# A change to a kernel

A Trainium2 kernel in raw Bass. Each change is traced through the code before it is run; then its result is given, and at the end why.

## The inputs

The reference program's inputs, by name, type and shape:

~~~text
x: float32 [4, 1024, 256]
ctx_1024: float32 [4, 77, 256]
L0_ffn_gate_w: float32 [16, 256]
L0_ffn_gate_b: float32 [16]
L0_ffn_We1: float32 [16, 256, 128]
L0_ffn_be1: float32 [16, 128]
L0_ffn_We2: float32 [16, 128, 256]
L0_ffn_be2: float32 [16, 256]
L0_ffn_We3: float32 [16, 256, 128]
L0_ffn_be3: float32 [16, 128]
L0_ffn_ws1: float32 [256, 256]
L0_ffn_bs1: float32 [256]
L0_ffn_ws2: float32 [256, 256]
L0_ffn_bs2: float32 [256]
L0_ffn_ws3: float32 [256, 256]
L0_ffn_bs3: float32 [256]
~~~

## The kernel

This version passes the check below. Parts that the changes do not touch are left out, as marked.

~~~python
import concourse.bass as bass
from concourse import mybir
ALU = mybir.AluOpType
ACT = mybir.ActivationFunctionType
AX = mybir.AxisListType
# ... lines 6 to 11 stand in the diff
CTX = 77
KC = D // P
CH = S // QUAD
# ... lines 15 to 17 left out
NT = (CTX + LANES - 1) // 2
# ... lines 19 to 21 left out
BACK = 64
PICK = 7
KR = BACK + NT
RUN = CH * (CTX + 1)
SEG = CH * (NT + LANES)
TILES = B * S // P
TOK = B * S
E = 16
G = 4
I = 128
MS = 2
# ... lines 33 to 39 stand in the diff
PW = 3 * B * XW // PICK
DUMP = 2 * TOK
# ... lines 42 to 45 left out
GT = 8
LAG = 2
# ... lines 48 to 50 left out
def build(nc, x, ctx, gate_w, gate_b, we1, be1, we2, be2, we3, be3, ws1, bs1, ws2, bs2, ws3, bs3, out):
# ... lines 52 to 54 left out
        return nc.alloc_psum_tensor(name, shape, dt)
    def sem(name):
# ... lines 57 to 67 stand in the diff
    def place(name, shape, dt=F32, at=None):
        cursor = top if at is None else at
        off = cursor[0]
        cursor[0] = off + size(shape, dt)
        assert cursor[0] <= nc.sbuf_usable_end, (name, cursor[0])
        return nc.alloc_sbuf_tensor_at(name, shape, dt, offset=off)
    ident = place("ident", [P, P])
# ... lines 75 to 77 left out
    sm = place("sm", [P, 10, CH])
# ... lines 79 to 87 left out
    xk = place("xk", [P, TILES, XW])
    w13_at = top[0]
    w13 = place("w13", [P, KC, E, WD])
    w2_at = top[0]
    w2 = place("w2", [P, E, WD])
    cost = place("cost", [P, CTX, CH], at=[w2_at])
    sw1 = place("sw1", [P, KC, MS * I])
    sw3 = place("sw3", [P, KC, MS * I])
    sw2 = place("sw2", [P, MS, D])
    sb1 = place("sb1", [P, MS])
# ... lines 98 to 104 stand in the diff
    ids = place("ids", [P, TILES])
    slot = place("slot", [P, 2, TILES], I32)
    wt = place("wt", [P, 2, TILES])
    etab = place("etab", [P, SLOT_TILES], I32)
    first_row = place("first_row", [P, E])
    lanes = place("lanes", [P, 8])
    landed = place("landed", [P, 8], I32)
    fill_row = place("fill_row", [P, E], I32)
    idx = place("idx", [P, 8], I32)
# ... lines 114 to 117 left out
    ctx_mean = place("ctx_mean", [CTX, B])
    low = top[0]
# ... lines 120 to 126 stand in the diff
    split_row = (split_at - r_at) // (4 * W)
    M = place("M", [P, NT, W])
    cst = place("cst", [P, NT, W])
    f_at = top[0]
    F = place("F", [P, NT, W])
    v_at = top[0]
    V = place("V", [P, NT + 1, W], BF16)
    A = place("A", [P, NT + 1, W], BF16)
    raw_at = top[0]
    raw = place("raw", [P, 2, NT, CH])
    xT = place("xT", [P, 2, KC, 4, P])
# ... lines 138 to 146 stand in the diff
    pick = place("pick", [CTX, KR], BF16, at=[pick_at])
    assert pick_at + size([CTX, KR], BF16) <= raw_at
    inv = place("inv", [P, CTX, CH], at=[f_at])
    rest = place("rest", [P, CTX, CH], at=[m_at])
    cursor = [low]
# ... lines 152 to 175 left out
    mask = place("mask", [P, 2, NT, CH], BF16, at=[r_at])
    maskU = place("maskU", [P, KR, CH], BF16, at=[raw_at])
    maskT = place("maskT", [KR, TILES, P], BF16, at=[m_at])
    cursor = [low]
# ... lines 180 to 183 left out
    gs, gk, gp = (place(n, [P, GT, G], at=cursor) for n in ("gs", "gk", "gp"))
# ... lines 185 to 211 stand in the diff
    silu_at = cursor[0]
    silu = place("silu", [P, 2, MS, 512], at=cursor)
    assert cursor[0] <= front_end, (cursor[0], front_end)
# ... lines 215 to 222 stand in the diff
    back = [place(f"back{g}", [P, 4, 2, D], at=cursor) for g in range(2)]
    assert cursor[0] <= prev_at
    back += [place("back2", [P, 4, 2, D], at=[low]), place("back3", [P, 4, 2, D], at=[r_at])]
    assert low + size([P, 4, 2, D], F32) <= r_at
    cursor = [w13_at]
    back += [place(f"back{g}", [P, 4, 2, D], at=cursor) for g in range(4, 8)]
    psT = [[ps(f"psT{h}{c}", [P, 4, P]) for c in range(KC)] for h in range(2)]
    psD = [ps(f"psD{h}", [P, 4, P]) for h in range(2)]
    psC = [ps(f"psC{i}", [P, 512]) for i in range(2)]
    psA = [psC[c][:, 0:B * CTX] for c in range(KC)]
    psM = psD[1][:, :, :].rearrange("p a b -> p (a b)")[:, 0:B * CTX]
    psS = psC[0][:, 384:384 + CTX]
    psG = psC[0][:, 464:464 + E]
    psW = psD[0][:, 0, 0:KC * E].rearrange("p (c e) -> p c e", c=KC)
    psQ = psC[1][0:CTX, 0:B * E].rearrange("i (b e) -> i b e", b=B)
    psL = psD[0][:, :, :].rearrange("p a b -> p (a b)").rearrange("p (t e) -> p t e", e=E)
# ... lines 239 to 245 stand in the diff
    def ys(u):
        return (ys_near, ys_far)[u % 8 // 4][:, u % 4, :]
    spare = psD[0][:, :, :].rearrange("p a b -> p (a b)")
# ... lines 249 to 258 left out
    def live(i, c):
        return not isinstance(i, int) or 0 <= 8 * i + c < SLOT_TILES
    def head(i, c):
        return isinstance(i, int) and 8 * i + c < 0
# ... lines 263 to 329 left out
    biases_loaded = sem("biases_loaded")
    expert_weights_loaded = sem("expert_weights_loaded")
    filled = sem("filled")
    fill_ready = sem("fill_ready")
# ... lines 334 to 347 left out
    ids_staged = sem("ids_staged")
# ... lines 349 to 364 left out
    x_gated = sem("x_gated")
# ... lines 366 to 378 stand in the diff
    silu_done = sem("silu_done")
# ... lines 380 to 385 left out
    etab_ready = sem("etab_ready")
    shared_small = sem("shared_small")
    tail_in = [sem(f"tail_in{i}") for i in range(8)]
# ... lines 389 to 394 stand in the diff
    passed = sem("passed")
# ... lines 396 to 400 left out
    def ends_out(b, lo, hi):
        at = PAD + b * (QUAD * RUN - PAD) + CH * lo
        dst = bass.AP(tensor=cost_skew.tensor, offset=at, ap=[[RUN, QUAD], [HALF + 2 * PAD * b, 2], [1, (hi - lo) * CH]])
# ... lines 404 to 427 left out
        return bass.AP(tensor=t, offset=lo * CH, ap=[[CTX * CH, P], [(CTX - hi - lo) * CH, 2], [1, (hi - lo) * CH]])
    with nc.Block() as block:
        @block.sync
        def _(sp):
            sp.dma_start(ctx_sb[:, :, :], ctx.rearrange("b i d -> i b d")).then_inc(ctx_loaded, 16)
            for g in range(4):
                sp.dma_start(xk[:, 8 * g:8 * g + 8, 0:D], x_rows[:, 8 * g:8 * g + 8, :]).then_inc(x_loaded[g], 16)
# ... lines 435 to 468 left out
            sp.dma_start(gb[:, :], gate_b.partition_broadcast(P)).then_inc(shared_small, 16)
# ... lines 470 to 476 stand in the diff
                sp.dma_start(mask_skew[:, :, lo:hi, :].rearrange("p s t k -> p s (t k)"),
                             mask[:, :, lo:hi, :].rearrange("p s t k -> p s (t k)")).then_inc(mask_out, 16)
                for rows in MASK_READS:
                    if rows[0] == lo:
                        sp.wait_ge(mask_out, 16 * (part + 1))
                        for h in range(2 if lo else 1):
                            for b in range(B):
                                sp.dma_start(*mask_rows(b, h, *rows)).then_inc(mask_in, 16)
            sp_row = [sp.alloc_register(f"sp_row{u}") for u in range(8)]
            sp.wait_ge(fill_rows_ready, 1)
# ... lines 487 to 502 stand in the diff
            sp.wait_ge(spare_filled, 16 * SPARE_TILES)
            sp.wait_ge(filled, 16 * E)
            sp.wait_ge(scattered[0], 32 * (GT - LAG) * (TILES // GT))
            sp.wait_ge(scattered[1], 32 * LAG * (TILES // GT))
            for u in range(8):
                load_slots(0, u)
            with sp.Fori(1, SLOT_TILES // 8) as i:
# ... lines 510 to 520 left out
            sp.wait_ge(h_ready, 2 * EARLY)
            for g in range(4):
                load_results(g)
            sp.wait_ge(y_done, SLOT_TILES)
            for g in range(4, 8):
                load_results(g)
            for g in range(7):
                sp.wait_ge(combined, g + 1)
                sp.dma_start(out_rows[:, 4 * g:4 * g + 4, :], xk[:, 4 * g:4 * g + 4, 0:D]).then_inc(out_done, 16)
            for j in range(2):
                sp.wait_ge(z_used, 2 * 7 + j + 1)
                sp.dma_start(out_rows[:, 28 + 2 * j:30 + 2 * j, :], xk[:, 28 + 2 * j:30 + 2 * j, 0:D]).then_inc(out_done, 16)
            for u in range(8):
                sp.wait_ge(res_out[u], 16 * len(range(u, SLOT_TILES, 8)))
            sp.wait_ge(out_done, 16 * 9)
        @block.gpsimd
        def _(pool):
            pool.memset(zeros[:, :], 0.0).then_inc(zeros_ready, 1)
            pool.memset(ident[:, :], 0.0).then_inc(pool_step, 1)
            pool.memset(ones[:, :], 1.0)
            pool.memset(eps[:, :], EPS)
            pool.memset(tiny[:, :], 1e-30).then_inc(fill_ready, 1)
            pool.memset(mean_w[:, :], 1.0 / D).then_inc(const_ready, 1)
            pool.wait_ge(pool_step, 1)
            pool.affine_select(out=ident[:, :], in_=ident[:, :], compare_op=ALU.not_equal, fill=1.0, base=0,
                               pattern=[[-1, P]], channel_multiplier=1).then_inc(const_ready, 1)
# ... lines 547 to 551 left out
            pool.affine_select(out=before[:, :], in_=before[:, :], compare_op=ALU.is_gt, fill=0.0, base=0,
                               pattern=[[1, P]], channel_multiplier=-1).then_inc(const_ready, 1)
            pool.affine_select(out=low_e[:, :, :], in_=low_e[:, :, :], compare_op=ALU.is_gt, fill=0.0, base=0,
                               pattern=[[1, G], [-1, G]], channel_multiplier=0).then_inc(const_ready, 1)
# ... lines 556 to 559 left out
            pool.iota(first_row[:, :], [[RG, E]], base=0, channel_multiplier=0,
                      allow_small_or_imprecise_dtypes=True).then_inc(const_ready, 1)
            for n, (lo, each) in enumerate(((0, TOK // (P // 2)), (P // 2, P // (P // 2)))):
                pool.wait_ge(const_ready, 7 + n)
                pool.iota(base_e[lo:lo + P // 2, :], [[each, E]], base=0, channel_multiplier=0,
                          allow_small_or_imprecise_dtypes=True).then_inc(const_ready, 1)
            pool.wait_ge(const_ready, 9)
            pool.iota(ids[:, :], [[2, TILES]], base=0, channel_multiplier=2 * TILES,
# ... lines 568 to 575 stand in the diff
            pool.tensor_copy(ctx_rest[:, :, :], ctx_sb[:, :, :])
            pool.tensor_copy(ctx_split[:, 0, :, 0:D], ctx_sb[:, :, :]).then_inc(split_step, 1)
# ... lines 578 to 588 left out
            for lo, hi, base, step in ((0, BACK, 0, -1), (BACK, KR, 1 - CTX, 1)):
                pool.affine_select(out=pick[:, lo:hi], in_=pick[:, lo:hi], compare_op=ALU.not_equal, fill=1.0, base=base,
                                   pattern=[[step, hi - lo]], channel_multiplier=1).then_inc(pick_ready, 1)
# ... lines 592 to 607 left out
            pool.iota(tile_no[:, :], [[1, SLOT_TILES]], base=0, channel_multiplier=0,
                      allow_small_or_imprecise_dtypes=True).then_inc(tables_ready, 1)
            pool.wait_ge(tables_ready, 1)
            pool.iota(tile_row[:, :], [[P, SLOT_TILES]], base=0, channel_multiplier=1,
                      allow_small_or_imprecise_dtypes=True).then_inc(tables_ready, 1)
            gathered_by = {1: 15, 2: 17, 3: 18, 5: 20, 14: 23, 16: 25, 17: 26, 21: 28, 30: 30, 31: 31, 32: 32}
            turned_by = {6: 5, 8: 6, 10: 7, 12: 8, 22: 9, 23: 10, 25: 11, 27: 12, 36: 13, 38: 14, 39: 15, 41: 16}
            ranked_by = {13: 2, 29: 3, 43: 4}
            h_by = {9: 1, 28: 4, 42: 6, 47: 7, 48: 8, 54: 9, 56: 10, 62: 11}
            z_by = {19: 1, 34: 3, 35: 4, 50: 5, 51: 6, 58: 7, 60: 8}
# ... lines 618 to 624 stand in the diff
                        pool.wait_ge(gathered, gathered_by[k])
# ... lines 626 to 629 left out
                    if k in h_by:
                        pool.wait_ge(h_ready, h_by[k])
# ... lines 632 to 639 stand in the diff
                    ins = pool.tensor_scalar(diag[:, w, u, :], ident[:, :], wt[:, w, TILES - 4 + u:TILES - 3 + u], None,
                                             ALU.mult)
            ins.then_inc(diag_ready, 1)
            def send(i, u):
                pool.wait_ge(y_read, 8 * i + u + 1)
                if not isinstance(i, int) or 8 * i + u + 4 <= SLOT_TILES:
                    pool.wait_ge(h_done, 8 * i + u + 4)
# ... lines 647 to 657 left out
        def _(act):
# ... lines 659 to 661 left out
            for c in range(KC):
                act.activation(ctxT[:, c, :, :].rearrange("p b i -> p (b i)"), psA[c], ACT.Copy,
                               scale=2.0).then_inc(ctxT_ready, 1)
# ... lines 665 to 674 left out
            def inverse_std(h):
                s = slice(CH // 2 * h, CH // 2 * (h + 1))
                act.wait_ge(var_ready, h + 1)
                act.activation(sm[:, 3, s], sm[:, 2, s], ACT.Ln).then_inc(log_ready, 1)
                act.wait_ge(log_ready, h + 1)
                act.activation(sm[:, 1, s], sm[:, 3, s], ACT.Exp, scale=-0.5).then_inc(std_ready, 1)
            def scaled(n):
                act.wait_ge(dist_ready, n + 1)
                act.wait_ge(norm_ready, n // 4 + 1)
                for k in range(4 * n, 4 * n + 4):
                    ins = act.activation(cost[:, :, k], psD[n % 2][:, k % 4, 0:CTX], ACT.Identity,
                                         scale=sm[:, 1, k:k + 1], bias=sm[:, 9, k:k + 1])
# ... lines 687 to 689 left out
            act.activation(gwT[:, :, :], psW, ACT.Copy).then_inc(gate_ready, 1)
            copy_turned(1)
            act.wait_ge(aa_spread, 1)
            act.activation(aa_row[:, :], psS, ACT.Copy).then_inc(row_ready, 1)
# ... lines 694 to 701 left out
            for part in range(len(PARTS)):
# ... lines 703 to 707 left out
                act.activation(r, c, ACT.Ln, bias=tiny[:, :]).then_inc(logged, 1)
                act.wait_ge(logged, part + 1)
                act.activation(r, r, ACT.Exp, scale=-0.5).then_inc(inverted, 1)
            def skewed(part):
                lo, hi = PARTS[part]
                act.wait_ge(cost_in[part], 32)
                act.activation(cst[:, lo:hi, 1:W].rearrange("p t (s k) -> p t s k", s=2),
                               raw[:, :, lo:hi, :].rearrange("p s t k -> p t s k"), ACT.Copy).then_inc(cst_ready, 1)
# ... lines 716 to 722 left out
            def mean_rows(lo, hi):
                for T in range(lo, hi):
                    if T >= 2:
                        act.wait_ge(x_mean_step, T - 1)
                    act.activation(psC[0][:, T % 2 * D:T % 2 * D + D], xk[:, T, 0:D], ACT.Copy, scale=-1.0 / D,
                                   accum_out=xk[:, T, XM:XW]).then_inc(x_mean_step, 1)
# ... lines 729 to 736 left out
            act.activation(ctx_sb[:, :, 0:E], psQ, ACT.Copy, scale=-0.5).then_inc(ctx_gate_read, 1)
# ... lines 738 to 742 left out
            for n in range(PICK):
                act.wait_ge(ctx_picked, n + 1)
                act.activation(ctx_parts[:, :, :, :].rearrange("r s b d -> r (s b d)")[:, PW * n:PW * n + PW],
                               psC[n % 2][0:KR, 0:PW], ACT.Copy).then_inc(picks_copied, 1)
# ... lines 747 to 751 left out
            act.activation(xk[:, :, D:XM], psL, ACT.Copy).then_inc(x_gate_ready, 1)
# ... lines 753 to 755 left out
            act.activation(minus[:, :], ident[:, :], ACT.Copy, scale=-1.0).then_inc(minus_ready, 1)
            act.activation(bs2_rows[0:1, :], bs2b[0:1, :], ACT.Copy)
            act.activation(bs2_part[:, 0, :], bs2b[:, :], ACT.Copy).then_inc(bs2_step, 1)
            act.wait_ge(bs2_left, 1)
            act.activation(bs2_rows[QUAD:QUAD + 1, :], psB[QUAD:QUAD + 1, :], ACT.Copy)
            act.activation(bs2_part[:, 1, :], psB, ACT.Copy).then_inc(bs2_step, 1)
            act.wait_ge(bs2_left, 2)
            act.activation(bs2_rows[2 * QUAD:2 * QUAD + 1, :], psB[2 * QUAD:2 * QUAD + 1, :],
                           ACT.Copy).then_inc(bs2_split, 1)
# ... lines 765 to 767 left out
            def mask_turns(g):
                act.wait_ge(mask_turned, g + 1)
                act.activation(maskT[:, GT * g + 4:GT * g + 8, :].rearrange("i t p -> i (t p)"),
# ... lines 771 to 777 stand in the diff
                act.activation(x2T[:, n // 2, :, lo:lo + 2 * P],
# ... lines 779 to 786 stand in the diff
            def shared_silu_half(g, m):
                act.wait_ge(h_ready, 2 * g + m + 1)
                if g >= 2:
                    act.wait_ge(z_ready, 2 * (g if g == 6 else g - 1))
                act.activation(silu[:, silu_half(g), m, :], psT[m][0][:, :, :].rearrange("p a b -> p (a b)"), ACT.Silu,
                               bias=sb1[:, m:m + 1]).then_inc(silu_ready, 1)
            def squares(*Ts):
                for T in Ts:
# ... lines 795 to 799 left out
                    act.activation(square[:, T % 2, :], xk[:, T, 0:D], ACT.Square, bias=xk[:, T, XM:XW],
                                   accum_out=sm[:, 2, T:T + 1]).then_inc(squared2, 1)
# ... lines 802 to 805 left out
            for g in range(TILES // GT):
# ... lines 807 to 809 left out
                act.activation(sm[:, 3, s], sm[:, 2, s], ACT.Ln, scale=1.0 / D, bias=eps[:, :]).then_inc(log2_ready, 1)
                act.wait_ge(log2_ready, g + 1)
                act.activation(sm[:, 1, s], sm[:, 3, s], ACT.Exp, scale=-0.5).then_inc(std2_ready, 1)
                squares(n, n + 1)
                exponentials(g)
                for pair in range(GT // 2):
# ... lines 816 to 824 stand in the diff
                else:
# ... lines 826 to 836 left out
            def act_step_of(i, c):
                q = 8 * i + c
                if live(i, c + 2):
# ... lines 840 to 842 left out
                    if not head(i, c - 2):
# ... lines 844 to 852 stand in the diff
                    if not head(i, c - 2):
                        act.wait_ge(gated, q - 1)
                    act.activation(sg[:, c % 2, :], psH[c % 4][:, 0:P], ACT.Silu,
                                   bias=w13f[:, bass.ds(e + D, 1)]).then_inc(silu_done, 1)
            act.wait_ge(etab_ready, 1)
            act.wait_ge(expert_weights_loaded, 112)
            pipeline(act, act_step_of)
            def scale_rows(g, *ws):
                act.wait_ge(tail_in[g], 16)
                for w in ws:
                    for T in range(4 * g, 4 * g + 4):
                        ins = act.activation(back[g][:, T % 4, w, :], back[g][:, T % 4, w, :], ACT.Copy,
                                             scale=wt[:, w, T:T + 1])
# ... lines 866 to 871 left out
            for u in range(4, 8):
                act.wait_ge(res_out[u], 16 * len(range(u, SLOT_TILES, 8)))
# ... lines 874 to 879 left out
        def _(pe):
            pe.wait_ge(const_ready, 2)
            pe.wait_ge(ctx_loaded, 16)
            for c in range(KC):
                for b in range(B):
                    mm = pe.transpose(psC[c][:, b * CTX:(b + 1) * CTX], ctx_sb[:, b, c * P:(c + 1) * P],
                                      ident[0:CTX, 0:CTX])
            mm.then_inc(ctx_turned, 1)
            pe.wait_ge(weights_loaded, 16)
            for c in range(KC):
                mm = pe.transpose(psW[:, c, :], gw[:, c * P:(c + 1) * P], ident[0:E, 0:E])
            mm.then_inc(gate_turned, 1)
            def centre():
                pe.wait_ge(ctxT_ready, KC)
                for c in range(KC):
                    mm = pe.matmul(psM, mean_w[:, :], ctxT[:, c, :, :].rearrange("p b i -> p (b i)"),
                                   start=(c == 0), stop=(c == KC - 1))
                mm.then_inc(mean_spread, 1)
                pe.wait_ge(squares_ready, KC)
                for b in range(B):
                    for c in range(KC):
                        mm = pe.matmul(psS[QUAD * b:QUAD * b + QUAD, :], ones[:, :], ctx_sq[:, c, b, :],
                                       start=(c == 0), stop=(c == KC - 1))
                mm.then_inc(aa_spread, 1)
# ... lines 904 to 907 left out
            def turn(n):
# ... lines 909 to 912 left out
                for c in range(KC):
                    for k in range(4):
                        mm = pe.transpose(psT[h][c][:, k, :], xk[:, 4 * n + k, c * P:(c + 1) * P], ident[:, :])
                mm.then_inc(turned, 1)
            def distances(n):
# ... lines 918 to 924 left out
                for k in range(4):
                    for b in range(B):
                        for c in range(KC):
                            mm = pe.matmul(psD[h][QUAD * b:QUAD * b + QUAD, k, 0:CTX],
                                           xT[:, h, c, k, QUAD * b:QUAD * b + QUAD], ctxT[:, c, b, :],
                                           start=(c == 0), stop=(c == KC - 1))
                mm.then_inc(dist_ready, 1)
# ... lines 932 to 939 left out
            for c in range(KC):
                mm = pe.matmul(psG, mean_w[:, :], gwT[:, c, :], start=(c == 0), stop=(c == KC - 1))
            mm.then_inc(gate_mean, 1)
            pe.wait_ge(gate_centred, 1)
            for b in range(B):
                for c in range(KC):
                    mm = pe.matmul(psQ[:, b, :], ctxT[:, c, b, :], gwT[:, c, :], start=(c == 0), stop=(c == KC - 1))
            mm.then_inc(ctx_gated, 1)
            def turn_nat(n):
                if n >= 2:
                    pe.wait_ge(nat_copied, n - 1)
                for c in range(KC):
                    for k in range(4):
                        mm = pe.transpose(psT[n % 2][c][:, k, :], xk[:, 4 * n + k, c * P:(c + 1) * P], ident[:, :])
                mm.then_inc(nat_turned, 1)
            def gate(n):
                pe.wait_ge(nat_copied, n + 1)
                for k in range(4):
                    for c in range(KC):
                        mm = pe.matmul(psL[:, 4 * n + k, :], xT[:, n % 2, c, k, :], gwT[:, c, :],
                                       start=(c == 0), stop=(c == KC - 1))
                mm.then_inc(x_gated, 1)
# ... lines 962 to 995 left out
            def turn_mask(T):
                dst = turned_bank(T // GT, T % GT // 4)[:, T % 4 * P:(T % 4 + 1) * P]
                pe.transpose(dst[0:BACK, :], maskU[:, 0:BACK, T], identb[:, :])
                mm = pe.transpose(dst[BACK:KR, :], maskU[:, BACK:KR, CH - 1 - T], identb[:, :])
                if T % GT == GT - 1:
                    mm.then_inc(mask_turned, 1)
            for T in range(2 * GT):
                turn_mask(T)
            def gather(T):
# ... lines 1005 to 1014 left out
                for part in range(3):
                    for b in range(B):
                        mm = pe.matmul(bank[QUAD * b:QUAD * b + QUAD, :], maskT[:, T, QUAD * b:QUAD * b + QUAD],
# ... lines 1018 to 1029 stand in the diff
                out_ = psR[:, GT * g:GT * g + GT, :]
                pe.matmul(out_, before[:, :], ohb[:, GT * g:GT * g + GT, :], start=True, stop=False)
                pe.matmul(out_, onesb[:, :], base_e[:, :].unsqueeze(1).to_broadcast([P, GT, E]), start=False, stop=False)
                if g:
                    pe.matmul(out_, onesb[:, :], prevb[:, g, :].unsqueeze(1).to_broadcast([P, GT, E]),
                              start=False, stop=False)
                for t in range(GT - 1):
                    later = GT - 1 - t
                    mm = pe.matmul(psR[:, GT * g + t + 1:GT * g + GT, :], onesb[:, :],
                                   ohb[:, GT * g + t, :].unsqueeze(1).to_broadcast([P, later, E]),
                                   start=False, stop=(t == GT - 2))
                mm.then_inc(ranked, 1)
            def shared_h_part(g, m, w):
# ... lines 1043 to 1051 left out
                for c in range(KC):
                    mm = pe.matmul(psT[m][w][:, :, :].rearrange("p a b -> p (a b)"),
                                   (sw1, sw3)[w][:, c, m * P:(m + 1) * P], x2T[:, g, c, :],
                                   start=(c == 0), stop=(c == KC - 1))
                if w:
                    mm.then_inc(h_ready, 1)
# ... lines 1058 to 1060 left out
            def shared_z_tile(g, j, u):
# ... lines 1062 to 1071 left out
                for m in range(MS):
                    mm = pe.matmul(z, silu[:, silu_half(g), m, (2 * j + u) * P:(2 * j + u + 1) * P], sw2[:, m, :],
                                   start=False, stop=(g < 7 and m == MS - 1))
                if g == 7:
# ... lines 1076 to 1078 left out
                    for w in range(2):
                        mm = pe.matmul(z, diag[:, w, 2 * j + u, :], back[7][:, 2 * j + u, w, :],
                                       start=False, stop=(w == 1))
                if u:
                    mm.then_inc(z_ready, 1)
# ... lines 1084 to 1131 left out
            pe.matmul(psN, onesb[:, :], prevb[:, TILES // GT, :], start=True, stop=True).then_inc(counted, 1)
            pe.wait_ge(x2T_ready, TILES // 2)
            warm_up(4, psD[0])
# ... lines 1135 to 1137 left out
                shared_z(g - 1)
# ... lines 1139 to 1154 stand in the diff
                        pe.wait_ge(gated, q - 3)
# ... lines 1156 to 1162 stand in the diff
                if live(i, c - 2):
                    e = expert(pe, pe_expert, c - 2)
                    pe.wait_ge(gated, q - 1)
                    if not head(i, c - 4):
                        pe.wait_ge(y_read, q - 3)
                    pe.matmul(psY[c % 2], hgT[:, (c - 2) % 4, :], w2f[:, bass.ds(e, D)],
                              start=True, stop=True).then_inc(y_done, 1)
            pe.wait_ge(etab_ready, 1)
# ... lines 1171 to 1175 left out
            pe.wait_ge(y_read, SLOT_TILES)
# ... lines 1177 to 1182 left out
        def _(dve):
# ... lines 1184 to 1193 left out
            def variance(s, ready):
# ... lines 1195 to 1200 left out
                dve.tensor_scalar(sm[:, 2, s], sm[:, 6, s], 1.0 / D, EPS, ALU.mult, ALU.add).then_inc(ready, 1)
# ... lines 1202 to 1214 left out
            def norms(h):
# ... lines 1216 to 1220 left out
                dve.tensor_tensor(sm[:, 9, s], sm[:, 6, s], t, ALU.mult).then_inc(norm_ready, 1)
# ... lines 1222 to 1229 left out
            dve.tensor_copy(identb[:, :], ident[:, :]).then_inc(parts_ready, 1)
# ... lines 1231 to 1404 left out
            def take(*Ts):
                for T in Ts:
# ... lines 1407 to 1409 left out
                    dve.tensor_tensor(xk[:, T, :], gather_bank(T), xk[:, T, :], ALU.add).then_inc(x2_ready, 1)
# ... lines 1411 to 1419 left out
            def shared_add(g):
                for j in range(2):
                    n = 2 * g + j
                    dve.wait_ge(z_ready, n + 1)
                    pair = xk[:, 2 * n:2 * n + 2, 0:D]
# ... lines 1425 to 1488 left out
            def place_rows(g):
# ... lines 1490 to 1492 left out
                link(dve.tensor_tensor(prod_s[:, :, :, :], psR[:, s, :].unsqueeze(1).to_broadcast(two), oh[:, :, s, :],
                                       ALU.mult))
# ... lines 1495 to 1501 stand in the diff
            dve.wait_ge(x_gate_ready, 1)
# ... lines 1503 to 1506 left out
            for g in range(TILES // GT):
# ... lines 1508 to 1516 left out
                dve.tensor_tensor(sm[:, 4, s], xk[:, s, XM], sm[:, 1, s], ALU.mult).then_inc(norm2_ready, 1)
# ... lines 1518 to 1548 left out
            dve.tensor_scalar(jump[:, :], te[:, :], -float(P), float(RG), ALU.mult, ALU.add)
            link(dve.tensor_tensor_scan(tend[:, :], one_e[:, :], te[:, :], 0.0, ALU.mult, ALU.add))
# ... lines 1551 to 1556 stand in the diff
            shared_act_half(TILES // GT - 1, 0)
            link(dve.tensor_reduce(tmp[:, 0:SLOT_TILES], passed_e[:, :, :], AX.X, ALU.add))
            shared_act_half(TILES // GT - 1, 1)
            dve.tensor_scalar(etab[:, :], tmp[:, 0:SLOT_TILES], float(E - 1), float(WD), ALU.min, ALU.mult)
# ... lines 1561 to 1567 stand in the diff
            for g in range(TILES // GT, EARLY + AHEAD):
                shared_act_half(g, 0)
# ... lines 1570 to 1572 left out
            def dve_step_of(i, c):
                q = 8 * i + c
                if live(i, c - 3):
# ... lines 1576 to 1580 left out
                    dve.tensor_tensor(ys(r), psY[r % 2], b2f[:, bass.ds(e, D)],
                                      ALU.add).then_inc(y_read, 1)
                if live(i, c + 2):
# ... lines 1584 to 1586 left out
                    if not head(i, c - 2):
                        dve.wait_ge(h_done, q - 1)
# ... lines 1589 to 1599 stand in the diff
                        dve.wait_ge(y_done, q - 3)
                    dve.scalar_tensor_tensor(out=hgT[:, c % 4, :], in0=psH[c % 4][:, P:2 * P],
                                             scalar=w13f[:, bass.ds(e + D + 1, 1)], in1=sg[:, c % 2, :],
                                             op0=ALU.add, op1=ALU.mult).then_inc(gated, 1)
            dve.wait_ge(biases_loaded, 16)
            dve.wait_ge(expert_weights_loaded, 112)
            pipeline(dve, dve_step_of)
            whole = (1, 2, 3, 4)
            parts_of = (0, 2, 4, 6, 8, 9, 10)
            def combine(g, w):
                rows = xk[:, 4 * g:4 * g + 4, 0:D]
                if g in whole or (g and w):
                    dve.wait_ge(scaled_rows, parts_of[g] - 1 + w)
                    ins = dve.tensor_tensor(rows, back[g][:, :, w, :], rows, ALU.add)
# ... lines 1614 to 1623 left out
            def shared_add_half(g, j):
                n = 2 * g + j
                dve.wait_ge(z_ready, n + 1)
                pair = xk[:, 2 * n:2 * n + 2, 0:D]
# ... lines 1628 to 1670 left out
~~~

## The check

Each version is built for the chip and then run in the instruction-level simulator with its race detector on. The run must end, and the outputs must be finite and agree with the reference within bounds. A version can fail by a data race, a semaphore race, a deadlock, NaN or inf, wrong values, a read of memory that it has not written, or a refusal by the build. The simulator fills memory that was never written with NaN and refuses most reads of bytes that still belong to an earlier tile.

## Change 1, to the kernel above

~~~diff
--- before.py
+++ after.py
@@ -6,6 +6,7 @@
 F32 = mybir.dt.float32
 BF16 = mybir.dt.bfloat16
 I32 = mybir.dt.int32
+U16 = mybir.dt.uint16
 P = 128
 QUAD = 32
 B, S, D = 4, 1024, 256
@@ -33,7 +34,8 @@
 SLOT_TILES = (2 * TOK + E * (P - 1)) // P
 SPARE_TILES = 16
 RG = TOK + P
-ROW = D + 2
+HALF_ROW = D + 16
+ROW = HALF_ROW
 WD = D + 2
 XW = D + E + 1
 XM = D + E
@@ -57,11 +59,12 @@
         return nc.alloc_semaphore(name)
     cost_skew = nc.dram_tensor("cost_skew", (2 * P * RUN + 4 * LANES * CH,), F32, kind="Internal").ap()
     mask_skew = nc.dram_tensor("mask_skew", (P, 2, NT + LANES, CH), BF16, kind="Internal").ap()
-    slot_rows = nc.dram_tensor("slot_rows", (E * RG + SPARE_TILES * P, ROW), F32, kind="Internal").ap()
+    slot_rows = nc.dram_tensor("slot_rows", (2 * (E * RG + SPARE_TILES * P), HALF_ROW), U16, kind="Internal").ap()
     results = nc.dram_tensor("results", (DUMP, D), F32, kind="Internal").ap()
+    slot_pairs = slot_rows.rearrange("(s h) q -> s (h q)", h=2)
     top = [(nc.sbuf_base + 63) // 64 * 64]
     def size(shape, dt):
-        n = 2 if dt is BF16 else 4
+        n = 2 if dt in (BF16, U16) else 4
         for k in shape[1:]:
             n *= k
         return (n + 31) // 32 * 32
@@ -98,7 +101,7 @@
     sb3 = place("sb3", [P, MS])
     gwT = place("gwT", [P, KC, E])
     gb = place("gb", [P, E])
-    fill = place("fill", [P, ROW])
+    fill = place("fill", [P, 2 * HALF_ROW], U16)
     before = place("before", [P, P], BF16)
     onesb = place("onesb", [P, P], BF16)
     base_e = place("base_e", [P, E], BF16)
@@ -120,7 +123,7 @@
     ends = place("ends", [P, 2, NT, CH])
     r_at = top[0]
     R = place("R", [P, NT + 1, W])
-    top[0] = r_at + 13504
+    top[0] = r_at + 12224
     m_at = top[0]
     split_at = m_at - size([CTX, 3, B, XW], BF16)
     ctx_split = place("ctx_split", [CTX, 3, B, XW], BF16, at=[split_at])
@@ -138,9 +141,9 @@
     ctx_sb = place("ctx_sb", [CTX, B, D])
     ctx_rest = place("ctx_rest", [CTX, B, D])
     ctxT = place("ctxT", [P, KC, B, CTX])
-    top[0] = max(top[0], m_at + 82336)
+    aa_row = place("aa_row", [P, CTX])
+    top[0] = max(top[0], m_at + 83968)
     front_end = top[0]
-    aa_row = place("aa_row", [P, CTX])
     ctx_parts = place("ctx_parts", [KR, 3, B, XW], BF16)
     root = place("root", [P, CTX, CH], at=[v_at])
     pick_at = v_at + size([P, CTX, CH], F32)
@@ -185,27 +188,30 @@
     r1, r2 = (place(n, [P, GT], at=cursor) for n in ("r1", "r2"))
     slotf = place("slotf", [P, 2, GT], at=cursor)
     te, tend, one_e, jump = (place(n, [P, E], at=cursor) for n in ("te", "tend", "one_e", "jump"))
+    tile_no = place("tile_no", [P, SLOT_TILES], at=cursor)
+    tile_row = place("tile_row", [P, SLOT_TILES], at=cursor)
+    rowtab = place("rowtab", [P, SLOT_TILES], I32, at=cursor)
+    rowf = place("rowf", [P, SLOT_TILES], at=cursor)
+    prevb = place("prevb", [P, TILES // GT + 1, E], BF16, at=cursor)
     assert cursor[0] <= r_at
     jumps = place("jumps", [P, SLOT_TILES, E], at=[low])
     cursor = [r_at]
     prod_s, prod_w = (place(n, [P, 2, GT, E], at=cursor) for n in ("prod_s", "prod_w"))
+    norm_at = cursor[0]
     passed_e = place("passed_e", [P, SLOT_TILES, E], at=cursor)
+    norm = place("norm", [P, 4, D], at=[norm_at])
     tmp = place("tmp", [P, 512], at=cursor)
     square = tmp[:, :].rearrange("p (two d) -> p two d", two=2)
-    tile_no = place("tile_no", [P, SLOT_TILES], at=cursor)
-    tile_row = place("tile_row", [P, SLOT_TILES], at=cursor)
     sg = place("sg", [P, 2, P], at=cursor)
     hgT = place("hgT", [P, 4, P], at=cursor)
-    rowtab = place("rowtab", [P, SLOT_TILES], I32, at=cursor)
-    rowf = place("rowf", [P, SLOT_TILES], at=cursor)
     assert cursor[0] <= m_at
     w_now = place("w_now", [P, 4, KC, 2 * I], at=[m_at])
     assert size([P, 4, KC, 2 * I], F32) <= size([KR, TILES, P], BF16)
     cursor = [m_at + size([KR, TILES, P], BF16)]
     stage_at = cursor[0]
-    stage = place("stage", [P, TILES, ROW], at=cursor)
+    stage = place("stage", [P, TILES, 2, HALF_ROW], U16, at=cursor)
+    stage_ids = stage[:, :, 0, D:D + 4].bitcast(F32)
     prev_at = cursor[0]
-    prevb = place("prevb", [P, TILES // GT + 1, E], BF16, at=cursor)
     x2T_at = cursor[0]
     x2T = place("x2T", [P, TOK // 512, KC, 512], at=cursor)
     diag = place("diag", [P, 2, 4, P], at=[x2T_at + 4 * size([P, KC, 512], F32)])
@@ -215,8 +221,8 @@
     ys_far = place("ys_far", [P, 4, D], at=[silu_at])
     b2 = place("b2", [P, E, WD], at=[prev_at])
     cursor = [stage_at]
-    xs = place("xs", [P, 8, ROW], at=cursor)
-    xsT = place("xsT", [P, 4, KC, P], at=cursor)
+    xsT = place("xsT", [P, 8, KC, P], at=cursor)
+    slot_ids = place("slot_ids", [P, 8, 2], at=cursor)
     ys_near = place("ys_near", [P, 4, D], at=cursor)
     assert cursor[0] <= prev_at
     cursor = [cursor[0]]
@@ -239,7 +245,6 @@
     psR = psD[1][:, :, :].rearrange("p a b -> p (a b)").rearrange("p (t e) -> p t e", e=E)
     psN = psC[0][:, 0:E]
     psB = psC[1][:, 0:D]
-    psX = [psD[h][:, 0:2, :].rearrange("p a b -> p (a b)") for h in range(2)]
     psH = [psT[0][h][:, 0:2, :].rearrange("p a b -> p (a b)") for h in range(2)] + [psC[h][:, 0:2 * P] for h in range(2)]
     psY = [psT[1][h][:, 0:2, :].rearrange("p a b -> p (a b)") for h in range(2)]
     psZ = [[psT[1][j][:, :, :].rearrange("p a b -> p (a b)") for j in range(2)], [psC[j][:, :] for j in range(2)]]
@@ -366,13 +371,12 @@
     x_gate_ready = sem("x_gate_ready")
     spare_filled = sem("spare_filled")
     staged = sem("staged")
+    normed = sem("normed")
     h_ready = sem("h_ready")
     silu_ready = sem("silu_ready")
     act_ready = sem("act_ready")
     z_ready = sem("z_ready")
     z_used = sem("z_used")
-    x_turned = sem("x_turned")
-    xT_copied = sem("xT_copied")
     h_done = sem("h_done")
     w_act = sem("w_act")
     w_dve = sem("w_dve")
@@ -389,6 +393,7 @@
     scattered = [sem(f"scattered{late}") for late in range(2)]
     split_step = sem("split_step")
     xs_loaded = [sem(f"xs_loaded{i}") for i in range(8)]
+    ids_loaded = [sem(f"ids_loaded{i}") for i in range(8)]
     res_out = [sem(f"res_out{i}") for i in range(8)]
     zeros_ready = sem("zeros_ready")
     bs2_loaded = sem("bs2_loaded")
@@ -470,7 +475,7 @@
             sp.dma_start(bs2b[:, :], bs2.partition_broadcast(P)).then_inc(bs2_loaded, 16)
             sp.wait_ge(fill_ready, 3)
             for n in range(SPARE_TILES):
-                sp.dma_start(slot_rows[E * RG + n * P:E * RG + (n + 1) * P, :], fill[:, :]).then_inc(spare_filled, 16)
+                sp.dma_start(slot_pairs[E * RG + n * P:E * RG + (n + 1) * P, :], fill[:, :]).then_inc(spare_filled, 16)
             for part, lo in enumerate(MASK_CUTS):
                 hi = NT if part == 0 else MASK_CUTS[part - 1]
                 sp.wait_ge(mask_ready, part + 1)
@@ -487,16 +492,19 @@
             for e in range(E):
                 sp.reg_load(sp_row[e % 4], fill_row[0:1, e:e + 1])
                 at = sp.snap(sp_row[e % 4], min_val=e * RG, max_val=e * RG + TOK)
-                sp.dma_start(slot_rows[bass.ds(at, P), :], fill[:, :]).then_inc(filled, 16)
+                sp.dma_start(slot_pairs[bass.ds(at, P), :], fill[:, :]).then_inc(filled, 16)
             sp.wait_ge(h_ready, 2 * 4)
             sp.dma_start(b2[:, :, 0:D], be2.partition_broadcast(P)).then_inc(biases_loaded, 16)
             def load_slots(i, u):
                 if u % 4 == 0:
                     load_four(sp, sp_row, rowtab, i, u)
-                at = sp.snap(sp_row[u % 8], min_val=0, max_val=E * RG + (SPARE_TILES - 1) * P)
-                sp.dma_start(xs[:, u, :], slot_rows[bass.ds(at, P), :]).then_inc(xs_loaded[u], 16)
+                at = sp.snap(sp_row[u % 8], min_val=0, max_val=2 * (E * RG + (SPARE_TILES - 1) * P))
+                rows = slot_rows[bass.ds(at, 2 * P), :]
+                sp.dma_start_transpose(xsT[:, u, :, :].bitcast(U16), rows[:, 0:D]).then_inc(xs_loaded[u], 16)
+                sp.dma_start(slot_ids[:, u, :].bitcast(U16), rows.rearrange("(s h) q -> s h q", h=2)[:, 0, D:D + 4]
+                             ).then_inc(ids_loaded[u], 16)
             def load_later(i, u):
-                sp.wait_ge(x_turned, 8 * i + u - 7)
+                sp.wait_ge(h_done, 8 * i + u - 7)
                 sp.wait_ge(id_copied, 8 * i + u - 7)
                 load_slots(i, u)
             sp.wait_ge(etab_ready, 1)
@@ -568,8 +576,9 @@
                       allow_small_or_imprecise_dtypes=True).then_inc(const_ready, 1)
             pool.iota(ramp[:, :], [[1, QUAD]], base=0, channel_multiplier=0,
                       allow_small_or_imprecise_dtypes=True).then_inc(ramp_ready, 1)
-            pool.memset(fill[:, 0:D], 0.0).then_inc(fill_ready, 1)
-            pool.iota(fill[:, D:ROW], [[1, 2]], base=DUMP, channel_multiplier=1,
+            pool.memset(fill[:, :].bitcast(F32), 0.0).then_inc(fill_ready, 1)
+            pool.wait_ge(fill_ready, 2)
+            pool.iota(fill[:, D:D + 4].bitcast(F32), [[1, 2]], base=DUMP, channel_multiplier=1,
                       allow_small_or_imprecise_dtypes=True).then_inc(fill_ready, 1)
             pool.memset(pick[:, :], 0.0).then_inc(pick_ready, 1)
             pool.wait_ge(ctx_loaded, 16)
@@ -618,7 +627,7 @@
             for T in range(TILES):
                 if T % GT == 0:
                     pool.wait_ge(routed, T // GT + 1)
-                    pool.wait_ge(staged, T + GT)
+                    pool.wait_ge(staged, (T + GT) // 2)
                 for w in range(2):
                     k = 2 * T + w
                     if k in gathered_by:
@@ -632,8 +641,8 @@
                     if k in z_by:
                         pool.wait_ge(z_ready, z_by[k])
                     pool.indirect_dma_start(
-                        out=slot_rows, out_offset=bass.IndirectOffsetOnAxis(ap=slot[:, w, T:T + 1], axis=0),
-                        in_=stage[:, T, :], in_offset=None).then_inc(scattered[T % GT // (GT - LAG)], 16)
+                        out=slot_pairs, out_offset=bass.IndirectOffsetOnAxis(ap=slot[:, w, T:T + 1], axis=0),
+                        in_=stage[:, T, :, :].rearrange("p h q -> p (h q)"), in_offset=None).then_inc(scattered[T % GT // (GT - LAG)], 16)
             pool.wait_ge(etab_ready, 1)
             for w in range(2):
                 for u in range(4):
@@ -771,7 +780,7 @@
                                turned_bank(g, 1), ACT.Copy).then_inc(maskT_act, 1)
             mask_turns(0)
             act.wait_ge(const_ready, CONSTS)
-            act.activation(stage[:, :, D:D + 1], ids[:, :].unsqueeze(2), ACT.Copy).then_inc(ids_staged, 1)
+            act.activation(stage_ids[:, :, 0:1], ids[:, :].unsqueeze(2), ACT.Copy).then_inc(ids_staged, 1)
             def turned2(n):
                 act.wait_ge(x2_turned, n + 1)
                 lo = n % 2 * 2 * P
@@ -779,8 +788,16 @@
                                psD[0][:, :, :].rearrange("p (c u) t -> p c (u t)", c=KC),
                                ACT.Copy).then_inc(x2T_ready, 1)
             def stage_tile(T):
-                act.activation(stage[:, T, 0:D], xk[:, T, 0:D], ACT.Identity, scale=sm[:, 1, T:T + 1],
-                               bias=sm[:, 4, T:T + 1]).then_inc(staged, 1)
+                if T % 2 == 0 and T >= 4:
+                    act.wait_ge(staged, T // 2 - 1)
+                act.activation(norm[:, T % 4, :], xk[:, T, 0:D], ACT.Identity, scale=sm[:, 1, T:T + 1],
+                               bias=sm[:, 4, T:T + 1]).then_inc(normed, 1)
+            def stage_halves(n):
+                act.wait_ge(normed, 2 * n + 2)
+                at = n % 2 * 2
+                act.activation(stage[:, 2 * n:2 * n + 2, :, 0:D],
+                               norm[:, at:at + 2, :].bitcast(U16).rearrange("p t (d h) -> p t h d", h=2),
+                               ACT.Copy).then_inc(staged, 1)
             def exponentials(g):
                 act.wait_ge(shifted, g + 1)
                 act.activation(orig[:, GT * g:GT * g + GT, :], t1[:, :, :], ACT.Exp).then_inc(expd, 1)
@@ -816,9 +833,11 @@
                     stage_tile(GT * g + 2 * pair)
                     if pair:
                         turned2(GT // 2 * g + pair - 1)
+                        stage_halves(GT // 2 * g + pair - 1)
                     stage_tile(GT * g + 2 * pair + 1)
                     if pair == 1:
                         squares(n + 2)
+                stage_halves(GT // 2 * g + GT // 2 - 1)
                 turned2(GT // 2 * g + GT // 2 - 1)
                 if g == 0:
                     mask_turns(2)
@@ -844,9 +863,6 @@
                         act.wait_ge(h_done, q - 1)
                     act.activation(w_now[:, (c + 2) % 4, 1, :], w13f[:, bass.ds(E * WD + e, 2 * I)],
                                    ACT.Copy).then_inc(w_act, 1)
-                    act.wait_ge(x_turned, q + 3)
-                    act.activation(xsT[:, (c + 2) % 4, :, :].rearrange("p c t -> p (c t)"),
-                                   psX[c % 2], ACT.Copy).then_inc(xT_copied, 1)
                 if live(i, c):
                     e = expert(act, act_expert, c)
                     act.wait_ge(h_done, q + 1)
@@ -1018,12 +1034,12 @@
                                        ctx_parts[:, part, b, :], start=(part == 0), stop=(part == 2))
                 mm.then_inc(gathered, 1)
             def turn2(n):
-                pe.wait_ge(staged, 2 * n + 2)
+                pe.wait_ge(normed, 2 * n + 2)
                 if n:
                     pe.wait_ge(x2T_ready, n)
                 for u in range(2):
                     for c in range(KC):
-                        mm = pe.transpose(psD[0][:, 2 * c + u, :], stage[:, 2 * n + u, c * P:(c + 1) * P], ident[:, :])
+                        mm = pe.transpose(psD[0][:, 2 * c + u, :], norm[:, (2 * n + u) % 4, c * P:(c + 1) * P], ident[:, :])
                 mm.then_inc(x2_turned, 1)
             def ranks(g):
                 pe.wait_ge(oh_ready, g + 1)
@@ -1139,16 +1155,8 @@
             pe_expert = [pe.alloc_register(f"pe_expert{u}") for u in range(8)]
             def pe_step_of(i, c):
                 q = 8 * i + c
-                if live(i, c + 2):
-                    r = c + 2
-                    pe.wait_ge(xs_loaded[r % 8], 16 * (i + r // 8 + 1))
-                    if not head(i, c):
-                        pe.wait_ge(xT_copied, q + 1)
-                    for k in range(KC):
-                        mm = pe.transpose(psX[r % 2][:, k * P:(k + 1) * P], xs[:, r % 8, k * P:(k + 1) * P], ident[:, :])
-                    mm.then_inc(x_turned, 1)
                 if live(i, c):
-                    pe.wait_ge(xT_copied, q + 1)
+                    pe.wait_ge(xs_loaded[c % 8], 16 * (i + c // 8 + 1))
                     pe.wait_ge(w_act, q + 1)
                     pe.wait_ge(w_dve, q + 1)
                     if not head(i, c - 4):
@@ -1156,7 +1164,7 @@
                     for lo in (0, I):
                         for k in range(KC):
                             mm = pe.matmul(psH[c % 4][:, lo:lo + P], w_now[:, c % 4, k, lo:lo + I],
-                                           xsT[:, c % 4, k, :], start=(k == 0), stop=(k == KC - 1))
+                                           xsT[:, c % 8, k, :], start=(k == 0), stop=(k == KC - 1))
                     mm.then_inc(h_done, 1)
                 if live(i, c + 1) and (c + 1) % 4 == 0:
                     load_four(pe, pe_expert, etab, i, c + 1)
@@ -1495,7 +1503,7 @@
                 link(dve.tensor_reduce(slotf[:, :, :], prod_s[:, :, :, :], AX.X, ALU.add))
                 if g == 0:
                     dve.wait_ge(ids_staged, 1)
-                dve.tensor_copy(stage[:, s, D + 1:ROW], slotf[:, 0, :].unsqueeze(2))
+                dve.tensor_copy(stage_ids[:, s, 1:2], slotf[:, 0, :].unsqueeze(2))
                 dve.tensor_copy(slot[:, :, s], slotf[:, :, :]).then_inc(routed, 1)
             dve.wait_ge(shared_small, 96)
             dve.wait_ge(const_ready, CONSTS)
@@ -1551,6 +1559,7 @@
             link(weigh(TILES // GT - 1))
             sq = [P, SLOT_TILES, E]
             dve.wait_ge(tables_ready, 2)
+            dve.wait_ge(staged, TILES // 2)
             link(dve.tensor_tensor(passed_e[:, :, :], tend[:, :].unsqueeze(1).to_broadcast(sq),
                                    tile_no[:, :].unsqueeze(2).to_broadcast(sq), ALU.is_le))
             start(dve.tensor_tensor(jumps[:, :, :], passed_e[:, :, :], jump[:, :].unsqueeze(1).to_broadcast(sq), ALU.mult))
@@ -1561,7 +1570,7 @@
             shared_add(TILES // GT - 2)
             link(dve.tensor_reduce(rowf[:, :], jumps[:, :, :], AX.X, ALU.add))
             link(dve.tensor_tensor(rowf[:, :], rowf[:, :], tile_row[:, :], ALU.add))
-            dve.tensor_copy(rowtab[:, :], rowf[:, :]).then_inc(etab_ready, 1)
+            dve.tensor_scalar(rowtab[:, :], rowf[:, :], 2.0, None, ALU.mult).then_inc(etab_ready, 1)
             link(dve.tensor_scalar(te[:, 0:8], lanes[:, :], tend[:, E - 1:E], -3.5, ALU.add, ALU.add))
             link(dve.tensor_scalar(te[:, 0:8], te[:, 0:8], 0.125, ROUND, ALU.mult, ALU.add))
             dve.tensor_scalar(landed[:, :], te[:, 0:8], -ROUND, 16.0, ALU.add, ALU.mult).then_inc(landed_ready, 1)
@@ -1589,11 +1598,11 @@
                     dve.tensor_copy(w_now[:, (c + 2) % 4, 0, :], w13f[:, bass.ds(e, 2 * I)]).then_inc(w_dve, 1)
                 if live(i, c):
                     e = expert(dve, dve_expert, c)
-                    dve.wait_ge(xs_loaded[c % 8], 16 * (i + c // 8 + 1))
+                    dve.wait_ge(ids_loaded[c % 8], 16 * (i + c // 8 + 1))
                     if not head(i, c - 8):
                         dve.wait_ge(res_out[c % 8], 16 * (i + c // 8))
-                    dve.scalar_tensor_tensor(out=idx[:, c % 8:c % 8 + 1], in0=xs[:, c % 8, D + 1:ROW],
-                                             scalar=rowf[:, bass.ds(q, 1)], in1=xs[:, c % 8, D:D + 1],
+                    dve.scalar_tensor_tensor(out=idx[:, c % 8:c % 8 + 1], in0=slot_ids[:, c % 8, 1:2],
+                                             scalar=rowf[:, bass.ds(q, 1)], in1=slot_ids[:, c % 8, 0:1],
                                              op0=ALU.not_equal, op1=ALU.add).then_inc(id_copied, 1)
                     dve.wait_ge(silu_done, q + 1)
                     if not head(i, c - 4):
~~~

### Trace

1. Hunks in the diff's order.
- `U16` is added. `ROW` becomes `HALF_ROW = 272`, and `slot_rows` becomes U16 with two half rows per slot, with `slot_pairs` as the paired view.
- `size` counts U16 as 2 bytes; `fill` becomes [P, 544] U16.
- `m_at` drops to `r_at + 12224`; `aa_row` moves before `front_end`, which becomes `m_at + 83968`.
- `tile_no`, `tile_row`, `rowtab`, `rowf` and `prevb` move into the `low` region; `norm` is laid over `passed_e`.
- `stage` becomes [P, 32, 2, 272] U16; `prevb` leaves the gap between `prev_at` and `x2T_at`.
- `xs` goes, `xsT` gets 8 slots, and `slot_ids` is new. `psX`, `x_turned` and `xT_copied` go; `normed` and `ids_loaded` come.
- SP loads with `dma_start_transpose` and a small id load, and `load_later` waits on `h_done`.
- ACT splits staging into `stage_tile` and `stage_halves`.
- PE reads `norm` in `turn2` and drops its slot transposes. DVE doubles `rowtab`, waits `staged`, and reads `slot_ids`.

2. `fill`. The increments of `fill_ready` are `tiny` (1), the memset (2) and the iota (3). The new `pool.wait_ge(fill_ready, 2)` orders memset before iota, and SP still waits for 3. The ids land at elements 256 to 259, byte 512, aligned for F32. This part is consistent.

3. Half rows. Does the transpose rebuild fp32? `stage_halves` reads `norm` as "p t (d h) -> p t h d", so half 0 holds low words and half 1 high words. U16 values pass through fp32 exactly. Row 2s+h of `rows[:, 0:D]` is half h of slot s. Transposed, element (d, 2s+h) falls in `xsT` as half h of fp32 slot s. The dtype is 2-byte, the target is SBUF, the issuer is SP, and only SP is shown transposing, which meets the Trainium skill's DMA transpose limits (DMA: Bandwidth & Descriptors). The doubled `rowtab` matches half-row indexing, while `rowf` stays in slot units for the `not_equal`.

4. `r_at` region. `prod_s` and `prod_w` take 2048 bytes, `passed_e` 79*16*4 = 5056, `tmp` 2048, `sg` 1024, `hgT` 2048: total 12224, exactly `m_at`. `norm` lies at 2048 to 6144, inside `passed_e`. `back3` covers 8192 bytes and `sg` starts at 9152, so they stay apart.

5. `norm` ring. `stage_tile(4)` waits `staged` 2 - 1 = 1, so pair 0 has been halved. PE's read of pair 0 is covered because `turned2(0)` stands in pair 1, before `stage_tile(4)`. Middle trip T=8 (g=1, pair 0): `turned2(2)` ran in pair 3 of g=0. Last trip T=30: `turned2(13)` ran in pair 14. `staged` ends at 16.

6. Does `passed_e` overwrite `norm` while PE still reads pair 15? `staged` 16 covers ACT only. However, PE issues `psN` with `counted` right before `pe.wait_ge(x2T_ready, TILES // 2)`, so `turn2(15)` must stand before it, or that wait could never be met. Matmuls complete in program order, and `tend` descends from the counts. The count chain orders the write after the reads.

7. Scatter wait. At T=0, `staged >= 4` means tiles 0 to 7; at T=24 it is 16. Correct. The pad columns of `stage` are never written under that name; the scatter reads them, but no load reads them back. The bytes lie over `M`, `cst`, `F`, `V` and `A`, whose writers are partly left out, so this stays undecided.

8. Moved tables. `jumps` takes 5056 bytes from `low`, and `tend` is read after `jumps` is written, so in the passing code `tend` and what follows it lie beyond `jumps`. The new tables come after `jump`, so they clear it too. The distance to `back2` (8192 bytes) depends on left-out lines.

9. The `prev_at` area. Old order: `prev_at`, then `prevb` (5*16*2 = 160 bytes), then `x2T`. New lines: `prev_at = cursor[0]` and `x2T_at = cursor[0]`, with nothing between. `b2 = place("b2", [P, E, WD], at=[prev_at])` takes 16*258*4 = 16512 bytes. One `x2T` group is 2*512*4 = 4096 bytes, so groups 0 to 3 end at 16384. Formerly group 4 began at 160 + 16384 = 16544, past `b2`. Now it begins at 16384, inside `b2`.

10. Does the DMA really touch those bytes? `sp.dma_start(b2[:, :, 0:D], ...)` writes expert 15 from word 15*258 = 3870 to 4125, bytes up to 16504. Word 4096 is column 226, so columns 226 to 255, 120 bytes per partition, fall on `x2T[:, 4, 0, 0:30]`.

11. Is the overlap ordered? SP waits `h_ready, 2 * 4`. `h_ready` rises once per (g, m), so 8 means groups 0 to 3 are done. Group 4 is read by `shared_h_part(4, ...)` with `x2T[:, g, c, :]`, whose completions are counts 9 and 10. No printed wait holds the DMA until those, nor PE until `biases_loaded`; the printed user of `biases_loaded` is DVE. So the DMA write and PE's read of the first 30 tokens of group 4 are unordered.

12. A second clash: `diag` sits at `x2T_at + 4 * size([P, KC, 512], F32)`, also byte 16384. Pool writes `diag[:, 0, 0, 0:30]` over `b2` of expert 15, and DVE then adds those columns as bias. Formerly `diag` began at 16544.

13. Remaining places. `xsT` 8192 + `slot_ids` 64 + `ys_near` 4096 + two `back` tiles of 8192 = 28736, below `stage`'s 34816. `silu` ends at 8192 + 34816 + 32768 + 8192 = 83968, the new `front_end`. PE waits `xs_loaded` directly; slot reuse waits `h_done` 8i+u-7, which covers the last reader of that slot.

14. Weighing. The handshakes close, but moving `prevb` removed the 160 bytes that kept `b2` off group 4 of `x2T` and off `diag`. The overlap holds on every run and no printed wait orders it. A data race on those bytes, reported between the `b2` load and PE's group 4 matmuls, is the expected first failure; wrong values would follow from the same bytes. The unwritten `stage` pads are a lesser possibility.

Verdict before the run: it fails with a data race (chance of passing: 6 in 100).

### Result

The version read memory that it had not written, or went out of bounds.

~~~text
RuntimeError: Attempt to read data for sbuf tensor stage_168 (id: 125) accessed memory that's potentially conflicting with
  - M_95 (line 76, 
~~~

## Trying a fix

Step 7 named the bytes: the message refuses a read of stage_168 over M_95, because the scatter takes all 544 elements of a tile while the pad columns were never written as `stage`; the message is cut after "line 76,". Steps 9 to 12 found a separate clash of `b2` with group 4 of `x2T` and `diag`, mended too.

~~~diff
--- before.py
+++ after.py
@@ -220,5 +220,6 @@
     assert cursor[0] <= front_end, (cursor[0], front_end)
     ys_far = place("ys_far", [P, 4, D], at=[silu_at])
-    b2 = place("b2", [P, E, WD], at=[prev_at])
+    b2 = place("b2", [P, E, WD], at=[prev_at - 128])
+    assert prev_at - 128 + size([P, E, WD], F32) <= x2T_at + 4 * size([P, KC, 512], F32)
     cursor = [stage_at]
     xsT = place("xsT", [P, 8, KC, P], at=cursor)
@@ -495,5 +496,4 @@
                 sp.dma_start(slot_pairs[bass.ds(at, P), :], fill[:, :]).then_inc(filled, 16)
             sp.wait_ge(h_ready, 2 * 4)
-            sp.dma_start(b2[:, :, 0:D], be2.partition_broadcast(P)).then_inc(biases_loaded, 16)
             def load_slots(i, u):
                 if u % 4 == 0:
@@ -513,4 +513,5 @@
             sp.wait_ge(scattered[0], 32 * (GT - LAG) * (TILES // GT))
             sp.wait_ge(scattered[1], 32 * LAG * (TILES // GT))
+            sp.dma_start(b2[:, :, 0:D], be2.partition_broadcast(P)).then_inc(biases_loaded, 16)
             for u in range(8):
                 load_slots(0, u)
@@ -781,5 +782,7 @@
             mask_turns(0)
             act.wait_ge(const_ready, CONSTS)
-            act.activation(stage_ids[:, :, 0:1], ids[:, :].unsqueeze(2), ACT.Copy).then_inc(ids_staged, 1)
+            act.activation(stage[:, :, :, D:HALF_ROW].bitcast(F32),
+                           ids[:, :].unsqueeze(2).unsqueeze(3).to_broadcast([P, TILES, 2, (HALF_ROW - D) // 2]),
+                           ACT.Copy).then_inc(ids_staged, 1)
             def turned2(n):
                 act.wait_ge(x2_turned, n + 1)
~~~

One ACT write now fills all eight trailing words of both halves before `ids_staged`; DVE then replaces word 1. `b2` ends exactly where group 4 and `diag` begin, and its 128 bytes on tile 31 are loaded only after every scatter. No space is added. Risks are the double broadcast, bytes of `maskU` under the longer `stage`, and `rowf` against `back2`, which rest on left-out lines, and the untested transposing load. Passing is somewhat likelier than not. Chance of passing: 57 in 100.

The patched version passed the check.

The run confirms that the two mends together suffice. It was not run on a chip, and no run tested either alone. The ACT write defines the trailing words before `ids_staged`; no slot load takes words 2 to 7 of half 0 or any trailing word of half 1, so there it satisfies the check. The new `b2` placement removes the overlap and gives up loading `be2` beside the scatters. The forecast's `maskU` and `rowf` risks were guesses at left-out lines.

## Why change 1 failed

The check's own rule decides: it refuses most reads of bytes that still belong to an earlier tile, this scatter's read among them, whoever uses the copied value. Before the change `ROW = D + 2`, and `0:D`, `D:D + 1` and `D + 1:ROW` filled the whole row.

The pad values are dead: slot loads take `rows[:, 0:D]` and `[:, 0, D:D + 4]`. A chip would scatter stale padding that nobody loads; by the printed code this fault is the checker's objection only (not run).

The trace in hindsight. Step 7 had the place, then set it aside as undecided over who wrote the bytes beneath, and noted that no load reads the pads back. Neither matters: whether those bytes were never written or are an earlier tile's, the check refuses the read. Step 14 thus ranked a certain fault below a race.

It also ignored time. By the printed lines the first scatter waits only for `routed` 1 and `staged` 4, while the `b2` load waits for `h_ready` 8, a count that `h_by` asks for only at `k` = 48; so the read likely comes first.

The arithmetic of steps 9 to 12 recounts correctly, but no run shown reported a fault from that overlap. Unlike the pads, those bytes are used, so by the printed code the overlap could give wrong values on a chip too (not run).

To carry over. When a row is widened with padding and moved whole by a DMA, list the writers of every element of the source row; under this check an unwritten pad fails at the read even if nobody uses the copied value.
